# A change to a kernel

A Trainium2 kernel in raw Bass. Each change is traced through the code before it is run; then its result is given, and at the end why.

## The inputs

From the reference program:

~~~python
kernel_name = 'mk_adaln_d1_jaxref_r2_58bae6'
_drawn_inputs = setup_inputs
def setup_inputs(seed: int=0):
    np.random.seed(seed)
    _w = jnp.asarray
    def _L0_attn_setup():
        import jax, jax.numpy as jnp
        import numpy as np
        B, T, D, H = (4, 512, 512, 16)
        key = jax.random.key(seed)
        ks = jax.random.split(key, 7)
        x = jax.random.normal(ks[0], (B, T, D), dtype=jnp.float32)
        scale = 0.02
        Wq = jax.random.normal(ks[1], (D, D), dtype=jnp.float32) * scale
        Wk = jax.random.normal(ks[2], (D, D), dtype=jnp.float32) * scale
        Wv = jax.random.normal(ks[3], (D, D), dtype=jnp.float32) * scale
        bq = jax.random.normal(ks[4], (D,), dtype=jnp.float32) * scale
        bk = jax.random.normal(ks[5], (D,), dtype=jnp.float32) * scale
        bv = jax.random.normal(ks[6], (D,), dtype=jnp.float32) * scale
        temperature = jnp.ones((H, 1, 1), dtype=jnp.float32)
        return {'x': x, 'Wq': Wq, 'bq': bq, 'Wk': Wk, 'bk': bk, 'Wv': Wv, 'bv': bv, 'temperature': temperature}
    _L0_attn_in = _L0_attn_setup()
    def _L0_ffn_setup():
        import jax, jax.numpy as jnp
        import numpy as np
        CAPACITY_FACTOR = 0.5
        key = jax.random.key(seed)
        ks = jax.random.split(key, 5)
        B, S, D, F = (4, 2048, 512, 2048)
        scale_in = 1.0 / np.sqrt(D)
        scale_ff = 1.0 / np.sqrt(F)
        return {'hidden_states': jax.random.normal(ks[0], (B, S, D), dtype=jnp.float32), 'w_router': jax.random.normal(ks[1], (D,), dtype=jnp.float32) * scale_in, 'W1': jax.random.normal(ks[2], (D, F), dtype=jnp.float32) * scale_in, 'b1': jnp.zeros((F,), dtype=jnp.float32), 'W2': jax.random.normal(ks[3], (F, D), dtype=jnp.float32) * scale_ff, 'b2': jnp.zeros((D,), dtype=jnp.float32)}
    _L0_ffn_in = _L0_ffn_setup()
    _L0_c = _w((lambda *s: np.random.randn(*s).astype(np.float32) * 0.05)(8, 512))
    _L0_wmod = _w((lambda *s: np.random.randn(*s).astype(np.float32) * 0.05)(512, 6 * 512) * 512 ** (-0.5))
    _d = {'L0_attn_x': _L0_attn_in['x'], 'L0_attn_Wq': _L0_attn_in['Wq'], 'L0_attn_bq': _L0_attn_in['bq'], 'L0_attn_Wk': _L0_attn_in['Wk'], 'L0_attn_bk': _L0_attn_in['bk'], 'L0_attn_Wv': _L0_attn_in['Wv'], 'L0_attn_bv': _L0_attn_in['bv'], 'L0_attn_temperature': _L0_attn_in['temperature'], 'L0_ffn_w_router': _L0_ffn_in['w_router'], 'L0_ffn_W1': _L0_ffn_in['W1'], 'L0_ffn_b1': _L0_ffn_in['b1'], 'L0_ffn_W2': _L0_ffn_in['W2'], 'L0_ffn_b2': _L0_ffn_in['b2'], 'L0_c': _L0_c, 'L0_wmod': _L0_wmod}
    _x0 = _d['L0_attn_x']
    _d['L0_attn_x'] = jax.random.normal(jax.random.fold_in(jax.random.key(seed), 1), (8, 1024, 512), dtype=_x0.dtype)
    del _x0
    return _d
def setup_inputs(seed=0):
    import zlib
    import numpy as np
    out = dict(_drawn_inputs(seed))
    spreads = {'L0_attn_temperature': (1.0, 0.6), 'L0_ffn_b1': (0.0, 0.8), 'L0_ffn_b2': (0.0, 0.711)}
    factors = {'L0_attn_Wq': 6.634,
     'L0_attn_bq': 8.0,
     'L0_attn_Wk': 7.442,
     'L0_attn_bk': 8.0,
     'L0_attn_Wv': 7.631,
     'L0_attn_bv': 8.0}
    for name, (base, spread) in spreads.items():
        noise = np.random.default_rng([zlib.crc32(name.encode()), seed]).standard_normal(out[name].shape)
        drawn = base * np.exp(spread * noise) if base else spread * noise
        out[name] = jnp.asarray(drawn.astype(out[name].dtype))
    for name, factor in factors.items():
        out[name] = (out[name] * factor).astype(out[name].dtype)
    return out
~~~

## The kernel

This version passes the check below. Parts that the changes do not touch are left out, as marked.

~~~python
from contextlib import ExitStack
import concourse.bass as bass
from concourse import mybir
P = 128
B, T, D = 8, 1024, 512
H = 16
DH = D // H
F = 2048
KEEP = T // 2
CC = D // P
FC = F // P
HG = P // DH
TG = HG * DH * 2
SUBS = 2
PAIRS = SUBS * (T // P)
GB = T // TG
NG = B * GB
NQ = T // P
WS = 64.0
# ... lines 20 to 23 left out
GATE_MIN = 0.25
# ... lines 25 to 35 left out
        def sb(name, shape, dt=F32):
            return ctx.enter_context(nc.sbuf_tensor(name, shape, dt))
        def sem(name):
            return ctx.enter_context(nc.semaphore(name))
# ... lines 40 to 42 left out
        self.earlier = sb("earlier", [P, P], BF16)
# ... lines 44 to 49 left out
        self.before = sb("before", [P, TB])
# ... lines 51 to 79 left out
def find_slots(nc, dve, r, tokens_b, count):
# ... lines 81 to 88 left out
    nc.vector.scalar_tensor_tensor(out=r.slot[:], in0=r.rank[:], scalar=r.first[:, 0:1], in1=r.drop[:],
                                   op0=ALU.add, op1=ALU.add).then_inc(r.s_slot, 1)
    nc.vector.tensor_scalar(r.first[:], r.first[:], float(KEEP), None, ALU.add).then_inc(r.s_rank, 1)
# ... lines 92 to 96 left out
def block_phases(nc, x, w_qkv, b_qkv, temperature, w_router, w_ffn, c, w_mod, out, h_rows, mod_rows, sel_rows, score_rows, r):
    scores = r.scores
    Wq, Wk, Wv = w_qkv
    bq, bk, bv = b_qkv
    W1, b1, W2, b2 = w_ffn
# ... lines 102 to 106 left out
    with ExitStack() as ctx:
        def sb(name, shape, dt):
            return ctx.enter_context(nc.sbuf_tensor(name, shape, dt))
        def pb(name, shape):
            return ctx.enter_context(nc.psum_tensor(name, shape, F32))
        def sem(name):
            return ctx.enter_context(nc.semaphore(name))
        W_LEN, H_LEN, S_LEN, KV_LEN = 2 * CC * D, 2 * CC * 2 * P, 2 * HG * 2 * D, 4 * D
        room1 = sb("room1", [P, 2 * CC * F], F16)
        room2 = sb("room2", [P, 2 * FC * D], F16)
        room3 = sb("room3", [P, 2, CC, D], F32)
        assert 3 * W_LEN + 2 * H_LEN == 2 * CC * F and S_LEN + 4 * KV_LEN == 2 * FC * D
        wq16, wk16, wv16 = (room1[:, i * W_LEN:(i + 1) * W_LEN].rearrange("p (z c n) -> p z c n", z=2, c=CC) for i in range(3))
        ident = sb("ident", [P, P], F32)
        bq_col = sb("bq_col", [P, CC], F32)
# ... lines 122 to 127 stand in the diff
        mod_now = sb("mod_now", [P, 2 * CC], F32)
        rows = sb("rows", [P, 4, D], F32)
        minus_half = sb("minus_half", [P, 2], F32)
        warm = sb("warm", [P, 1], F32)
        xt = [room3[:, (i + 1) // 2, 2 * ((i + 1) % 2):2 * ((i + 1) % 2) + 2, :] for i in range(3)] + [sb("xt3", [P, SUBS, D], F32)]
        xhat = room3[:, 0, 0:2, :]
        stats1 = sb("stats1", [P, SUBS, 6], F32)
        mv1 = sb("mv1", [P, SUBS, 2], F32)
        var1 = sb("var1", [P, SUBS], F32)
        nmean1 = sb("nmean1", [P, SUBS], F32)
        rstd1 = sb("rstd1", [P, SUBS], F32)
        hT16 = [room1[:, 3 * W_LEN + i * H_LEN:3 * W_LEN + (i + 1) * H_LEN].rearrange("p (a c n) -> p a c n", a=2, c=CC) for i in range(2)]
        k16, v16 = (room2[:, S_LEN + i * KV_LEN:S_LEN + (i + 1) * KV_LEN].rearrange("p (a n) -> p a n", a=2) for i in range(2))
        hT32 = room2[:, S_LEN + 2 * KV_LEN:S_LEN + 3 * KV_LEN].bitcast(F32).rearrange("p (c n) -> p c n", c=CC)
        kv32 = [room2[:, S_LEN + 3 * KV_LEN + i * 2 * D:S_LEN + 3 * KV_LEN + (i + 1) * 2 * D].bitcast(F32) for i in range(2)]
        stacks = [room2[:, 0:S_LEN].rearrange("p (k h n) -> p k h n", k=2, h=HG), sb("stacks1", [P, 2, HG, 2 * D], F16)]
        qT = [sb(f"qT{i}", [P, CC, 2 * P], F32) for i in range(2)]
        qn = sb("qn", [P, 2, 2, 2, DH], F32)
# ... lines 146 to 149 left out
        x2 = [sb(f"x2_{i}", [P, SUBS, D], F32) for i in range(2)]
        stats2 = sb("stats2", [P, SUBS, 6], F32)
        mv2 = sb("mv2", [P, SUBS, 2], F32)
        var2 = sb("var2", [P, SUBS], F32)
        nmean2 = sb("nmean2", [P, SUBS], F32)
        rstd2 = sb("rstd2", [P, SUBS], F32)
# ... lines 156 to 166 stand in the diff
        w1_16 = room1[:].rearrange("p (z c n) -> p z c n", z=2, c=CC)
        w2_16 = room2[:].rearrange("p (z f n) -> p z f n", z=2, f=FC)
        stage = room3
        b1_col = sb("b1_col", [P, FC], F32)
# ... lines 171 to 174 left out
        f_hi0 = qT[0][:].rearrange("p c n -> p (c n)").bitcast(F16).rearrange("p (c n) -> p c n", c=CC)
# ... lines 176 to 178 left out
        hs = [k_bias[:], late[:, 2 * CC * KEEP:].bitcast(F32).rearrange("p (k n) -> p k n", k=KT)]
# ... lines 180 to 190 left out
        s_b = sem("s_b")
# ... lines 192 to 208 left out
        acc_out = sem("acc_out")
        y_gb = sem("y_gb")
        y_w = sem("y_w")
# ... lines 212 to 217 stand in the diff
        s_x = [sem(f"s_x{i}") for i in range(4)]
        s_ga = sem("s_ga")
        s_rows = sem("s_rows")
        s_modst = sem("s_modst")
        s_stk = [[[sem(f"s_stk{k}{i}{s}") for s in range(SUBS)] for i in range(2)] for k in range(2)]
        s_st = [sem(f"s_st{i}") for i in range(2)]
        s_id = sem("s_id")
        s_idle = sem("s_idle")
        s_const = sem("s_const")
# ... lines 227 to 243 stand in the diff
        s_bn1 = sem("s_bn1")
        s_agg1 = sem("s_agg1")
        s_var1 = sem("s_var1")
        s_r1 = sem("s_r1")
        s_xhat = sem("s_xhat")
# ... lines 249 to 251 left out
        s_ht = sem("s_ht")
        kv_pe = sem("kv_pe")
        kv_evac = sem("kv_evac")
# ... lines 255 to 258 left out
        q_evac = sem("q_evac")
# ... lines 260 to 265 left out
        acc_free = sem("acc_free")
# ... lines 267 to 276 left out
        wm_stage = [probs[:, 2 * j:2 * j + 2, :].rearrange("p a (b n) -> p (a b) n", n=D) for j in range(4)]
        wm_stage += [stacks[1][:, j].bitcast(F32).rearrange("p a n -> p (a n)").rearrange("p (c n) -> p c n", c=CC) for j in range(2)]
        w_stage = [stacks[0][:, j].bitcast(F32).rearrange("p a n -> p (a n)").rearrange("p (c n) -> p c n", c=CC) for j in range(2)]
        w_stage += [hbuf[:].rearrange("p a b n -> p (a b) n")]
        bk_stage = kv32[1]
# ... lines 282 to 308 left out
            for par in range(2):
                body(B // 2 - 1, par, False, par == 1, True)
        def n_of(bb, par, per, off):
# ... lines 312 to 319 stand in the diff
                sp.sem_inc(s_st[i], 16)
            sp.dma_start(c_sb[:], c).then_inc(s_c, 16)
            def load_x(i, n):
                for h2 in range(2):
# ... lines 324 to 356 stand in the diff
            def store_rows(n, par):
                for h2 in range(2):
                    for t in range(2):
# ... lines 360 to 370 stand in the diff
            def store_scores(k):
                with nc.allow_non_contiguous_dma(reason="4 byte scores, a few thousand in all"):
                    sp.dma_start(score_rows[k].rearrange("(t p) -> p t", p=P), scores[:, bass.ds(k * TB + 2, TB)]).then_inc(s_sc, 16)
            def load_scores(bat):
                sp.dma_start(r.srow[:], score_rows[bat].partition_broadcast(P)).then_inc(r.s_srow, 16)
            def load_kept(bb, par):
                with nc.allow_non_contiguous_dma(reason="number and weight of 512 tokens"):
                    sp.wait_ge(r.s_sel, n_of(bb, par, 16 * TB, 16 * TB))
                    sp.dma_start(kept[:, par], sel_b[bb * 2 + par]).then_inc(s_kept[par], 16)
            def load_weights(j):
                k = j // 2
                if j % 2 == 0:
                    src = W1[:, k * D:(k + 1) * D].rearrange("(c p) n -> p c n", p=P)
                else:
                    src = W2[k * 4 * P:(k + 1) * 4 * P, :].rearrange("(k p) n -> p k n", p=P)
                if j >= 2:
                    sp.wait_ge(w_lo, j - 1)
                sp.dma_start(stage[:, j % 2], src).then_inc(s_stage[j], 16)
            def body(b, last):
# ... lines 390 to 392 left out
                for g in range(GB):
                    if g == 0:
                        sp.wait_ge(acc_free, b * (GB * SUBS) + 2)
                        sp.dma_start(rows[:, 0, :], mod_rows[b, 0].partition_broadcast(P)).then_inc(s_ga, 16)
# ... lines 397 to 437 left out
            def ffn(bb, par, first, last, peeled):
                sp.wait_ge(y_done, n_of(bb, par, KT, 0) + 1)
                sp.dma_start(gb_row[:, par], mod_rows[bb * 2 + par, 3].partition_broadcast(P)).then_inc(s_gb[par], 16)
# ... lines 441 to 451 left out
        def _(pe):
            def scores_of(b, g, p, h2):
                v = ring_at(p, h2)
                hq, i = 2 * (p // NQ) + h2, p % NQ
                pe.wait_ge(slot_free, freed(b, g, v))
                for half in range(2):
                    mm = nc.tensor.matmul(slot(g, v)[:, half * D:(half + 1) * D],
# ... lines 459 to 479 stand in the diff
                        yield
                mm.then_inc(q_pe, 1)
            def transposes(dst):
                for cc in range(CC):
                    for s in range(SUBS):
                        mm = nc.tensor.transpose(dst[:, (cc * SUBS + s) * P:(cc * SUBS + s + 1) * P],
                                                 xhat[:, s, cc * P:(cc + 1) * P], ident[:])
                mm.then_inc(t_pe, 1)
            def whole(piece):
                for _ in piece:
                    pass
            def products(p):
                i = p % NQ
                for h2 in range(2):
                    for half in range(2):
                        at = DH * (2 * h2 + half)
                        mm = nc.tensor.matmul(acc[at:at + DH, :], qn[:, (p // 2) % 2, p % 2, h2, :],
                                              probs[:, (2 * p + h2) % PROBS, half * D:(half + 1) * D],
# ... lines 498 to 546 stand in the diff
                    pe.wait_ge(s_gh[par], bb * (16 * KT) + 16 * KT)
                for kt in range(KT):
                    mm = nc.tensor.transpose(dst[:, kt * P:(kt + 1) * P], hs[par][:, kt, cc * P:(cc + 1) * P], ident[:])
                mm.then_inc(ft_pe, 1)
            def body(b, last):
                for g in range(GB):
# ... lines 553 to 556 left out
                    for p in range(PAIRS):
# ... lines 558 to 562 left out
                        if p in (LAG, LAG + NQ):
                            pe.wait_ge(acc_free, b * (GB * SUBS) + g * SUBS + (p - LAG) // NQ + 2)
                        products((p - LAG) % PAIRS).then_inc(pv_done, 1)
                        scores_of(b, g, p, 1)
                        if end:
                            if p in KEPT_AT:
                                cc = KEPT_AT.index(p)
                                if cc == 0:
                                    pe.wait_ge(q_evac, 2 * NG)
# ... lines 572 to 574 left out
                        elif p < 12:
                            if p % 3 == 0:
                                if p == 0:
                                    pe.wait_ge(s_ht, b * GB + g + 2)
                                    pe.wait_ge(q_evac, n2)
# ... lines 580 to 606 left out
            def ff1(bb, par, f):
# ... lines 608 to 611 left out
                for t, (cc, a, z) in enumerate(terms):
                    mm = nc.tensor.matmul(ff[f % 2], w1_16[:, z, cc, f * P:(f + 1) * P], fT16[par][a][:, cc, :],
                                          start=(t == 0), stop=(t == len(terms) - 1))
                mm.then_inc(ff1_pe, 1)
            def ff2_of(bb, par, f):
# ... lines 617 to 621 left out
                for kt in range(KT):
                    for t, (a, z) in enumerate(((0, 0), (0, 1), (1, 0))):
                        mm = nc.tensor.matmul(ff2[kt], g16[:, f % 2, a, kt * P:(kt + 1) * P], w2_16[:, z, f, :],
                                              start=(f == 0 and t == 0), stop=(f == FC - 1 and t == 2))
                mm.then_inc(ff2_pe, 1)
            def ffn(bb, par, first, last, peeled):
# ... lines 628 to 630 left out
                for f in range(FC):
# ... lines 632 to 634 left out
                    if not last and f >= FC - CC:
                        cc, nb, npar = f - (FC - CC), bb + (par == 1), 1 - par
                        if first and cc == 1:
                            pe.wait_ge(acc_free, 2 * NG + 1)
# ... lines 639 to 641 left out
                ff2_of(bb, par, FC - 1)
            batches(pe, ffn)
        @block.scalar
# ... lines 645 to 657 stand in the diff
                for cc in range(CC):
                    a = nc.scalar.activation(hT32[:, cc, :].rearrange("q (t h d) -> q h t d", t=2, h=HG),
# ... lines 660 to 670 stand in the diff
                u = 2 * p + h2
                act.wait_ge(max_done, unit_no(b, g, u))
                if h2 == 0:
                    act.wait_ge(pv_done, pair_no(b, g, p))
                nc.scalar.activation(probs[:, u % PROBS, :], slot(g, ring_at(p, h2)), ACT.Exp,
                                     bias=nmax[:, u % PROBS:u % PROBS + 1],
# ... lines 677 to 690 stand in the diff
                if j % 2 == 0:
                    dst = w1_16[:, 0, :, k * D:(k + 1) * D]
                else:
                    dst = w2_16[:, 0, 4 * k:4 * (k + 1), :]
                nc.scalar.activation(dst, stage[:, j % 2], ACT.Identity, scale=WS).then_inc(w_hi, 1)
            def kept_high(bb, par, cc, src):
                act.wait_ge(ft_pe, n_of(bb, par, CC, cc + 1))
                nc.scalar.activation(fT16[par][0][:, cc, :], src, ACT.Identity).then_inc(ft_hi, 1)
            def body(b, last):
                for g in range(GB):
# ... lines 701 to 703 left out
                    for p in range(PAIRS):
# ... lines 705 to 709 left out
                        if last and g == 1 and p == 0:
                            act.wait_ge(s_dot, 2 * (NG - 3))
                            nc.scalar.activation(r.e_neg[:, 0:LAST * TB], scores[:, 2:2 + LAST * TB], ACT.Exp, scale=-1.0).then_inc(s_exps, 1)
# ... lines 713 to 735 left out
            def ffn(bb, par, first, last, peeled):
                for f in range(FC):
                    act.wait_ge(g_split, n_of(bb, par, FC, f + 1))
                    act.wait_ge(ff1_pe, n_of(bb, par, FC, f + 1))
                    nc.scalar.activation(g32[:, f % 2, :], ff[f % 2], ACT.Gelu_apprx_tanh, bias=b1_col[:, f:f + 1],
                                         scale=1.0 / WS).then_inc(gelu_done, 1)
# ... lines 742 to 747 left out
                    if first and f == 6:
                        act.wait_ge(s_dot, 2 * NG + 2)
                        nc.scalar.activation(r.e_neg[:, LAST * TB:], scores[:, 2 + LAST * TB:], ACT.Exp, scale=-1.0).then_inc(s_exps, 1)
# ... lines 751 to 759 left out
            act.wait_ge(s_b, 16)
            batches(act, ffn)
        @block.vector
        def _(dve):
# ... lines 764 to 770 left out
            dve.sem_inc(g_split, 2)
            nc.vector.memset(rsum[:], 1.0)
            nc.vector.memset(qT[1][:], 0.0)
# ... lines 774 to 786 stand in the diff
            def stats_of_x(buf, s, loads):
                dve.wait_ge(s_x[buf], loads)
                nc.vector.bn_stats(stats1[:, s, :], xt[buf][:, s, :]).then_inc(s_bn1, 1)
            def aggregate(count):
                wait_alone(s_bn1, count * 2)
                for s in range(SUBS):
                    st = nc.vector.bn_aggr(mv1[:, s, :], stats1[:, s, :])
                st.then_inc(s_agg1, 1)
# ... lines 795 to 848 stand in the diff
                                               accum_out=scores[:, bass.ds(b * (2 * GB) + 2 * g + s, 1)]).then_inc(s_dot, 1)
            def gated(b, g, s):
# ... lines 851 to 853 left out
                nc.vector.tensor_tensor(x2[g % 2][:, s, :], acc[:], rows[:, 0, :], ALU.mult).then_inc(acc_free, 1)
            def stats_of_x2(b, g, s):
                dve.wait_ge(x2_done, b * GB + g + 1)
                nc.vector.bn_stats(stats2[:, s, :], x2[(g + 1) % 2][:, s, :]).then_inc(s_bn2, 1)
            def aggregate2(b, g):
                wait_alone(s_bn2, b * (2 * GB) + 2 * (g + 1))
                for s in range(SUBS):
                    st = nc.vector.bn_aggr(mv2[:, s, :], stats2[:, s, :])
                st.then_inc(s_agg2, 1)
            def q_over_sums(b, g, quad):
# ... lines 864 to 866 left out
                nc.vector.reciprocal(rinv[:, par, :], rsum[:, par, :]).then_inc(inv_done, 1)
                if quad == 0:
                    dve.wait_ge(q_evac, b * (2 * GB) + 2 * (g + 1))
                dve.wait_ge(inv_done, b * (GB * PAIRS // 2) + g * (PAIRS // 2) + quad + 2)
                at = (i // CC) * P + s * 2 * DH
                nc.vector.tensor_tensor(
                    qn[:, par], qT[g % 2][:, i % CC:i % CC + 2, at:at + 2 * DH].rearrange("p c (h j) -> p c h j", j=DH),
                    rinv[:, par, :].rearrange("p (c h) -> p c h", c=2).unsqueeze(3).broadcast_to([P, 2, 2, DH]),
                    ALU.mult).then_inc(qn_done, 1)
            dve.wait_ge(s_xhat, 2)
# ... lines 877 to 882 stand in the diff
                dve.wait_ge(s_exps, count)
                nc.vector.tensor_scalar(r.e_neg[:, part], r.e_neg[:, part], 1.0, None, ALU.add).then_inc(s_tok, 1)
                dve.wait_ge(s_tok, 2 * count)
                nc.vector.reciprocal(r.tokens[:, part, 1], r.e_neg[:, part]).then_inc(s_tok, 1)
            def low_part(j):
                k = j // 2
                dve.wait_ge(w_hi, j + 1)
                if j % 2 == 0:
                    hi, lo = (w1_16[:, z, :, k * D:(k + 1) * D] for z in range(2))
                else:
                    hi, lo = (w2_16[:, z, 4 * k:4 * (k + 1), :] for z in range(2))
                nc.vector.scalar_tensor_tensor(out=lo, in0=stage[:, j % 2], scalar=WS, in1=hi, op0=ALU.mult,
# ... lines 895 to 898 left out
            def kept_low(bb, par, cc, src):
                dve.wait_ge(ft_hi, n_of(bb, par, CC, cc + 1))
                nc.vector.tensor_tensor(fT16[par][1][:, cc, :], src, fT16[par][0][:, cc, :], ALU.subtract).then_inc(ft_lo, 1)
# ... lines 902 to 1052 left out
        def _(pool):
# ... lines 1054 to 1061 left out
            for j in range(P // DH):
# ... lines 1063 to 1065 left out
                part = r.earlier[rows_j].rearrange("q (h t d) -> q h t d", h=2, t=2)
# ... lines 1067 to 1076 left out
            def normed(dst, src, mv, var, nmean, rstd, s_agg, s_var, s_r, s_out, count):
                wait_alone(s_agg, count)
                nc.gpsimd.tensor_scalar(nmean[:], mv[:, :, 0], -1.0, None, ALU.mult)
                nc.gpsimd.tensor_scalar(var[:], mv[:, :, 1], EPS, None, ALU.add).then_inc(s_var, 1)
# ... lines 1081 to 1086 left out
            def split_hT(par, count, evacuated):
                wait_alone(*evacuated)
                nc.gpsimd.tensor_scalar(hT16[par][:, 0], hT32[:], 1.0, 1.0, ALU.mult, ALU.mult).then_inc(s_hi, 1)
                pool.wait_ge(s_hi, count)
                nc.gpsimd.tensor_tensor(hT16[par][:, 1], hT32[:], hT16[par][:, 0], ALU.subtract).then_inc(s_ht, 1)
            def split_kv(g, kk, count):
                dst = (k16, v16)[kk // 2][:, :, (kk % 2) * D:(kk % 2 + 1) * D]
                row = k_bias[:, g, :] if kk < 2 else v_bias[:]
                pool.wait_ge(kv_evac, count)
                nc.gpsimd.tensor_tensor(kv32[kk % 2][:], kv32[kk % 2][:], row, ALU.add).then_inc(kv_bias, 1)
                wait_alone(kv_bias, count)
                nc.gpsimd.tensor_scalar(dst[:, 0], kv32[kk % 2][:], 1.0, 1.0, ALU.mult, ALU.mult).then_inc(kv_hi, 1)
                pool.wait_ge(kv_hi, count)
                nc.gpsimd.tensor_tensor(dst[:, 1], kv32[kk % 2][:], dst[:, 0], ALU.subtract).then_inc(kv_split, 1)
            def normed_x(i, count):
                normed(xhat, xt[i], mv1, var1, nmean1, rstd1, s_agg1, s_var1, s_r1, s_xhat, count)
# ... lines 1103 to 1112 stand in the diff
                x2_b = x2[(g + 1) % 2]
                pool.wait_ge(acc_free, b * (GB * SUBS) + g * SUBS + 2)
                nc.gpsimd.tensor_tensor(x2_b[:], x2_b[:], xt[(g + 3) % 4][:], ALU.add).then_inc(x2_done, 1)
            def normed_before(b, g):
                par = (g + 1) % 2
                pool.wait_ge(s_st[par], b * (128 * GB // 2) + 128 * (g // 2) + 16)
                normed(hbuf[:, par], x2[par], mv2, var2, nmean2, rstd2, s_agg2, s_var2, s_r2, s_xh2, b * GB + g + 1)
            def times_row(dst, a, row, op, done):
                nc.gpsimd.tensor_tensor(dst, a, rows[:, row:row + 1, :].broadcast_to([P, SUBS, D]), op).then_inc(s_hm, 1)
                pool.wait_ge(s_hm, done)
            def h_times(b, g):
                h = hbuf[:, (g + 1) % 2]
# ... lines 1125 to 1134 left out
            def base_plus(b, g):
                par = (g + 1) % 2
                nc.gpsimd.tensor_tensor(base[:, par], base[:, par], x2[par][:], ALU.add).then_inc(post_done, 1)
            def behind_qn(b, g, j):
                wait_alone(qn_done, b * (GB * PAIRS // 2) + g * (PAIRS // 2) + j + 2)
            pool.wait_ge(s_modst, 16)
# ... lines 1141 to 1232 left out
def bass_adaln_block(nc, x, Wq, bq, Wk, bk, Wv, bv, temperature, w_router, W1, b1, W2, b2, c, wmod, out):
    h_rows = nc.dram_tensor("h_rows", (B * T, D), F32, kind="Internal").ap()
    mod_rows = nc.dram_tensor("mod_rows", (B, 4, D), F32, kind="Internal").ap()
# ... lines 1236 to 1258 left out
~~~

## The check

Each version is built for the chip and then run in the instruction-level simulator with its race detector on. The run must end, and the outputs must be finite and agree with the reference within bounds. A version can fail by a data race, a semaphore race, a deadlock, NaN or inf, wrong values, a read of memory that it has not written, or a refusal by the build. The simulator fills memory that was never written with NaN and refuses most reads of bytes that still belong to an earlier tile.

## Change 1, to the kernel above

~~~diff
--- before.py
+++ after.py
@@ -122,6 +122,7 @@
         k_bias = sb("k_bias", [P, GB, D], F32)
         v_bias = sb("v_bias", [P, D], F32)
         router_row = sb("router_row", [P, D], F32)
+        temp_all = sb("temp_all", [P, H], F32)
         temp_col = sb("temp_col", [P, GB], F32)
         tempw_col = sb("tempw_col", [P, GB], F32)
         mod_table = sb("mod_table", [P, B + 1, 2 * CC], F32)
@@ -156,11 +157,13 @@
         hbuf = sb("hbuf", [P, 2, SUBS, D], F32)
         base = sb("base", [P, 2, SUBS, D], F32)
         dot_out = sb("dot_out", [P, 2, D], BF16)
-        c_sb, c_e = x2[0][0:B, 0], x2[0][0:B, 1]
+        c_sb = x2[0][0:B, 0]
+        c_exp = sb("c_exp", [P, CC, B], F32)
         cT = sb("cT", [P, CC, B], F32)
-        mod_b = base[0:B].rearrange("b i p d -> b (i p) d")
-        mod_t = qT[0][0:B].rearrange("b (i c) n -> b i (c n)", i=2)
-        sign, size = hbuf[0:B, 0, 0], hbuf[0:B, 0, 1]
+        mod_c = sb("mod_c", [P, CC, B, 4], F32)
+        sign = sb("sign", [P, CC, B], F32)
+        size = sb("size", [P, CC, B], F32)
+        mod_b = base[0:4 * B, 0, 0]
         acc = pb("acc", [P, D])
         sc = pb("sc", [P, SLOTS, 2 * D])
         pj = pb("pj", [P, D])
@@ -212,6 +215,7 @@
         y_done = sem("y_done")
         s_out = [sem(f"s_out{i}") for i in range(2)]
         s_c = sem("s_c")
+        s_bk = sem("s_bk")
         s_in = sem("s_in")
         s_w = [sem(f"s_w{i}") for i in range(3)]
         s_wm = [sem(f"s_wm{i}") for i in range(6)]
@@ -227,17 +231,16 @@
         s_v = sem("s_v")
         s_wsplit = sem("s_wsplit")
         s_ce = sem("s_ce")
-        s_silu = sem("s_silu")
         s_ct = sem("s_ct")
         s_ctc = sem("s_ctc")
         s_mod = sem("s_mod")
-        s_modc = sem("s_modc")
+        s_modg = sem("s_modg")
         s_modv = sem("s_modv")
-        s_mt = sem("s_mt")
         s_zero = sem("s_zero")
         s_sc = sem("s_sc")
         s_exps = sem("s_exps")
         s_tok = sem("s_tok")
+        s_temp = sem("s_temp")
         s_bias = sem("s_bias")
         s_table = sem("s_table")
         s_now = sem("s_now")
@@ -312,8 +315,10 @@
             return bb * (2 * per) + (per * par + off)
         def only(per, off):
             return off
-        def mod_bank(j):
-            return sc[0:B, j // 2, (j % 2) * D:(j % 2 + 1) * D]
+        mod_cols = sc[:, 0, 0:6 * CC * B].rearrange("p (j c b) -> p j c b", j=6, c=CC)
+        mod_rows_ps = sc[0:4 * B, 1, 0:D]
+        kv_first = [pj[:], sc[:, 1, 0:D], sc[:, 1, D:2 * D], acc[:]]
+        q_first = [pj[:], acc[:]]
         @block.sync
         def _(sp):
             for i in range(2):
@@ -324,33 +329,32 @@
                     for t in range(2):
                         at = DH * (2 * h2 + t)
                         sp.dma_start(xt[i][at:at + DH], x_g[n, h2, t]).then_inc(s_x[i], 16)
-            load_x(0, 0)
             def stage_mod(j):
                 m = MOD_ORDER[j]
                 sp.dma_start(wm_stage[j], w_mod[:, m * D:(m + 1) * D].rearrange("(c p) n -> p c n", p=P)).then_inc(s_wm[j], 16)
+            def stage_w(k, w):
+                sp.dma_start(w_stage[k], w.rearrange("(c p) n -> p c n", p=P)).then_inc(s_w[k], 16)
+            load_x(0, 0)
             stage_mod(0)
             stage_mod(1)
-            for k, w in enumerate((Wk, Wv)):
-                sp.dma_start(w_stage[k], w.rearrange("(c p) n -> p c n", p=P)).then_inc(s_w[k], 16)
-            sp.dma_start(bk_stage, bk.partition_broadcast(P)).then_inc(s_in, 16)
+            sp.dma_start(bk_stage, bk.partition_broadcast(P)).then_inc(s_bk, 16)
+            sp.dma_start(temp_all[:], temperature.rearrange("h a b -> (h a b)").partition_broadcast(P)).then_inc(s_bk, 16)
+            stage_w(0, Wk)
+            load_x(1, 1)
+            stage_mod(2)
+            stage_w(1, Wv)
             sp.dma_start(v_bias[:], bv.partition_broadcast(P)).then_inc(s_in, 16)
-            sp.dma_start(router_row[:], w_router.partition_broadcast(P)).then_inc(s_in, 16)
-            with nc.allow_non_contiguous_dma(reason="512 biases and 16 temperatures, once"):
+            with nc.allow_non_contiguous_dma(reason="512 biases, once"):
                 sp.dma_start(bq_col[:], bq.rearrange("(c p) -> p c", p=P)).then_inc(s_in, 16)
-                sp.dma_start(b1_col[:], b1.rearrange("(f p) -> p f", p=P)).then_inc(s_b, 16)
-                t_hq = temperature.rearrange("(g q) a b -> q (g a b)", q=HG)
-                for hq in range(HG):
-                    sp.dma_start(temp_col[DH * hq:DH * (hq + 1), :], t_hq[hq].partition_broadcast(DH)).then_inc(s_in, 16)
-            stage_mod(2)
-            sp.dma_start(w_stage[2], Wq.rearrange("(c p) n -> p c n", p=P)).then_inc(s_w[2], 16)
-            load_x(1, 1)
+            stage_w(2, Wq)
+            load_x(2, 2)
             for j in range(3, 6):
                 stage_mod(j)
-            load_x(2, 2)
-            def replicate(m_par, k, split_count):
+            sp.dma_start(router_row[:], w_router.partition_broadcast(P)).then_inc(s_in, 16)
+            def replicate(m_par, k, split_count, heads=range(HG)):
                 src, parts = ((k16, (0, 0, 1, 1)), (v16, (0, 1, 0, 1)))[k]
                 sp.wait_ge(kv_split, split_count)
-                for hq in range(HG):
+                for hq in heads:
                     for blk in range(P // DH):
                         sp.dma_start(stacks[m_par][DH * blk:DH * (blk + 1), k, hq, :],
                                      src[DH * hq:DH * (hq + 1), parts[blk], :]).then_inc(s_stk[k][m_par][hq // 2], 16)
@@ -360,11 +364,14 @@
                         at = DH * (2 * h2 + t)
                         sp.dma_start(h_g[n, h2, t], hbuf[at:at + DH, par]).then_inc(s_st[par], 16)
                         sp.dma_start(out_g[n, h2, t], base[at:at + DH, par]).then_inc(s_st[par], 16)
-            sp.wait_ge(s_wsplit, 6)
-            replicate(0, 0, 2)
-            replicate(0, 1, 4)
+            sp.wait_ge(s_wsplit, 4)
+            for heads in (range(0, HG // 2), range(HG // 2, HG)):
+                replicate(0, 0, 2, heads)
+                replicate(0, 1, 4, heads)
             sp.wait_ge(s_modv, 1)
-            sp.dma_start(mod_rows, mod_b).then_inc(s_modst, 16)
+            sp.dma_start(mod_rows.rearrange("b r n -> (b r) n"), mod_b).then_inc(s_modst, 16)
+            with nc.allow_non_contiguous_dma(reason="2048 biases, once"):
+                sp.dma_start(b1_col[:], b1.rearrange("(f p) -> p f", p=P)).then_inc(s_b, 16)
             sp.wait_ge(s_modst, 16)
             def number(e):
                 return e if isinstance(e, int) else sp.snap(e)
@@ -459,21 +466,21 @@
                                           stacks[g % 2][:, 0, hq, i * P:(i + 1) * P],
                                           stacks[g % 2][:, 1, hq, half * D:(half + 1) * D], start=True, stop=True)
                 mm.then_inc(score_pe, 1)
-            def kv_slice(par, kk):
+            def kv_slice(par, kk, dst=pj[:]):
                 w, p = (wk16, wv16)[kk // 2], kk % 2
                 terms = [(cc, a, z) for cc in range(CC) for a, z in ((0, 0), (1, 0), (0, 1))]
                 for t, (cc, a, z) in enumerate(terms):
-                    mm = nc.tensor.matmul(pj[:], hT16[par][:, a, cc, p * P:(p + 1) * P], w[:, z, cc, :],
+                    mm = nc.tensor.matmul(dst, hT16[par][:, a, cc, p * P:(p + 1) * P], w[:, z, cc, :],
                                           start=(t == 0), stop=(t == len(terms) - 1))
                     if t in (3, 7):
                         yield
                 mm.then_inc(kv_pe, 1)
-            def q_slice(par, s):
+            def q_slice(par, s, dst=pj[:]):
                 for ci in range(2):
                     co = 2 * s + ci
                     terms = [(cc, a, z) for cc in range(CC) for a, z in ((0, 0), (1, 0), (0, 1))]
                     for t, (cc, a, z) in enumerate(terms):
-                        mm = nc.tensor.matmul(pj[:, ci * 2 * P:(ci + 1) * 2 * P],
+                        mm = nc.tensor.matmul(dst[:, ci * 2 * P:(ci + 1) * 2 * P],
                                               wq16[:, z, cc, co * P:(co + 1) * P], hT16[par][:, a, cc, :],
                                               start=(t == 0), stop=(t == len(terms) - 1))
                     if ci == 0:
@@ -498,49 +505,50 @@
                                               start=(i == 0), stop=(i == NQ - 1))
                 return mm
             pe.wait_ge(s_id, 2)
-            pe.wait_ge(s_silu, 1)
+            pe.wait_ge(s_c, 16)
             for cc in range(CC):
-                mm = nc.tensor.transpose(pj[:, cc * B:(cc + 1) * B], c_e[:, cc * P:(cc + 1) * P], ident[0:B, 0:B])
+                mm = nc.tensor.transpose(pj[:, cc * B:(cc + 1) * B], c_sb[:, cc * P:(cc + 1) * P], ident[0:B, 0:B])
             mm.then_inc(s_ct, 1)
-            pe.wait_ge(s_ctc, 1)
             def modulate(j):
                 pe.wait_ge(s_wm[j], 16)
                 for cc in range(CC):
-                    mm = nc.tensor.matmul(mod_bank(j % 4), cT[:, cc, :], wm_stage[j][:, cc, :], start=(cc == 0), stop=(cc == CC - 1))
+                    for ci in range(CC):
+                        mm = nc.tensor.matmul(mod_cols[:, j, cc], wm_stage[j][:, ci, cc * P:(cc + 1) * P], cT[:, ci, :],
+                                              start=(ci == 0), stop=(ci == CC - 1))
                 mm.then_inc(s_mod, 1)
+            def keys_or_values(kk):
+                if kk % 2 == 0:
+                    pe.wait_ge(s_wsplit, 2 + kk)
+                whole(kv_slice(0, kk, kv_first[kk]))
+            pe.wait_ge(s_ctc, 1)
             modulate(0)
             modulate(1)
-            pe.wait_ge(s_mt, 1)
-            for k in range(2 * CC):
-                src = mod_t[:, k // CC, (k % CC) * P:(k % CC + 1) * P]
-                mm = nc.tensor.transpose(pj[:, k * B:(k + 1) * B], src, ident[0:B, 0:B])
-            mm.then_inc(s_ct, 1)
             pe.wait_ge(s_xhat, 1)
             transposes(sc[:, 2, :])
+            pe.wait_ge(s_ht, 1)
+            keys_or_values(0)
+            keys_or_values(1)
             modulate(2)
-            pe.wait_ge(s_ht, 1)
-            pe.wait_ge(s_table, 1)
-            for kk in range(4):
-                if kk % 2 == 0:
-                    pe.wait_ge(s_wsplit, 2 + kk)
-                if kk >= 1:
-                    pe.wait_ge(kv_evac, kk)
-                whole(kv_slice(0, kk))
-                if kk < 3:
-                    modulate(3 + kk)
+            keys_or_values(2)
+            pe.wait_ge(acc_free, 1)
+            keys_or_values(3)
             pe.wait_ge(t_evac, 1)
             pe.wait_ge(s_xhat, 2)
             transposes(sc[:, 2, :])
+            for j in range(3, 6):
+                modulate(j)
             pe.wait_ge(kv_evac, 4)
             pe.wait_ge(s_wsplit, 6)
-            whole(q_slice(0, 0))
-            pe.wait_ge(q_evac, 1)
-            whole(q_slice(0, 1))
+            whole(q_slice(0, 0, q_first[0]))
+            pe.wait_ge(s_v, 10)
+            for cc in range(CC):
+                mm = nc.tensor.transpose(mod_rows_ps[:, cc * P:(cc + 1) * P], mod_c[:, cc].rearrange("p b r -> p (b r)"), ident[:])
+            mm.then_inc(s_ct, 1)
+            whole(q_slice(0, 1, q_first[1]))
             pe.wait_ge(q_evac, 2)
             pe.wait_ge(t_evac, 2)
-            pe.wait_ge(s_modc, 1)
+            pe.wait_ge(s_modv, 1)
             pe.wait_ge(qn_done, 1)
-            pe.wait_ge(acc_free, 1)
             products(NQ)
             def transpose_kept(bb, par, cc, dst):
                 if cc == 0:
@@ -645,13 +653,13 @@
         def _(act):
             act.wait_ge(s_const, 1)
             nc.scalar.activation(warm[:], warm[:], ACT.Exp).then_inc(slot_free, SLOTS)
-            act.wait_ge(s_c, 16)
-            nc.scalar.activation(c_e[:], c_sb[:], ACT.Exp, scale=-1.0).then_inc(s_ce, 1)
-            def evac_kv(g, kk, count, free):
+            act.wait_ge(s_ct, 1)
+            nc.scalar.activation(c_exp[:], pj[:, 0:CC * B].rearrange("p (c b) -> p c b", c=CC), ACT.Exp, scale=-1.0).then_inc(s_ce, 1)
+            def evac_kv(g, kk, count, free, src=pj[:]):
                 act.wait_ge(kv_pe, count)
                 if free is not None:
                     act.wait_ge(kv_split, free)
-                nc.scalar.activation(kv32[kk % 2][:], pj[:], ACT.Identity,
+                nc.scalar.activation(kv32[kk % 2][:], src, ACT.Identity,
                                      scale=tempw_col[:, g:g + 1] if kk < 2 else 1.0 / WS).then_inc(kv_evac, 1)
             def evac_t(src, count):
                 act.wait_ge(t_pe, count)
@@ -660,11 +668,11 @@
                                              src[:, cc * 2 * P:(cc + 1) * 2 * P].rearrange("q (h t d) -> q h t d", t=2, h=HG),
                                              ACT.Identity, bias=mod_now[:, CC + cc:CC + cc + 1], scale=mod_now[:, cc:cc + 1])
                 return a
-            def evac_q(par, s, count):
+            def evac_q(par, s, count, src=pj[:]):
                 act.wait_ge(q_pe, count)
                 for ci in range(2):
                     cc = 2 * s + ci
-                    a = nc.scalar.activation(qT[par][:, cc, :], pj[:, ci * 2 * P:(ci + 1) * 2 * P], ACT.Identity,
+                    a = nc.scalar.activation(qT[par][:, cc, :], src[:, ci * 2 * P:(ci + 1) * 2 * P], ACT.Identity,
                                              bias=bq_col[:, cc:cc + 1], scale=1.0 / WS)
                 a.then_inc(q_evac, 1)
             def exp_unit(b, g, p, h2, entries=1):
@@ -677,14 +685,14 @@
                                      accum_out=rsum[:, (u // 4) % 2, u % 4:u % 4 + 1]).then_inc(slot_free, entries)
             act.wait_ge(s_now, 1)
             evac_t(sc[:, 2, :], 1).then_inc(t_evac, 1)
-            act.wait_ge(s_in, 8 * 16)
             act.wait_ge(s_bias, 2)
             for kk in range(4):
-                evac_kv(0, kk, kk + 1, kk - 1 if kk >= 2 else None)
+                evac_kv(0, kk, kk + 1, kk - 1 if kk >= 2 else None, kv_first[kk])
             act.wait_ge(s_ht, 1)
             evac_t(sc[:, 2, :], 2).then_inc(t_evac, 1)
-            evac_q(0, 0, 1)
-            evac_q(0, 1, 2)
+            act.wait_ge(s_in, 3 * 16)
+            for i in range(2):
+                evac_q(0, i, i + 1, q_first[i])
             def high_part(j):
                 k = j // 2
                 act.wait_ge(s_stage[j], 16)
@@ -774,13 +782,11 @@
             nc.vector.memset(qn[:], 0.0).then_inc(qn_done, 1)
             nc.vector.memset(acc[:], 0.0).then_inc(acc_free, 1)
             dve.wait_ge(s_ce, 1)
-            nc.vector.tensor_scalar(mod_t[:, 0, :], c_e[:], 1.0, None, ALU.add).then_inc(s_v, 1)
+            nc.vector.tensor_scalar(c_exp[:], c_exp[:], 1.0, None, ALU.add).then_inc(s_v, 1)
             dve.wait_ge(s_v, 1)
-            nc.vector.reciprocal(mod_t[:, 1, :], mod_t[:, 0, :]).then_inc(s_v, 1)
+            nc.vector.reciprocal(c_exp[:], c_exp[:]).then_inc(s_v, 1)
             dve.wait_ge(s_v, 2)
-            nc.vector.tensor_tensor(c_e[:], c_sb[:], mod_t[:, 1, :], ALU.mult).then_inc(s_silu, 1)
-            dve.wait_ge(s_ct, 1)
-            nc.vector.tensor_copy(cT[:], pj[:, 0:CC * B].rearrange("p (c b) -> p c b", b=B)).then_inc(s_ctc, 1)
+            nc.vector.tensor_tensor(cT[:], pj[:, 0:CC * B].rearrange("p (c b) -> p c b", c=CC), c_exp[:], ALU.mult).then_inc(s_ctc, 1)
             def wait_alone(s, count):
                 dve.wait_ge(s, count)
                 dve.sem_inc(s_idle, 1)
@@ -795,54 +801,62 @@
             for s in range(SUBS):
                 stats_of_x(0, s, 64)
             aggregate(1)
-            dve.wait_ge(s_mod, 1)
-            nc.vector.tensor_scalar(mod_t[:, 0, :], mod_bank(0), 1.0, None, ALU.add)
-            dve.wait_ge(s_mod, 2)
-            nc.vector.tensor_copy(mod_t[:, 1, :], mod_bank(1)).then_inc(s_mt, 1)
-            dve.wait_ge(s_ct, 2)
-            tab = pj[:, 0:2 * CC * B].rearrange("p (k b) -> p b k", b=B)
-            nc.vector.tensor_copy(mod_table[:, B, :], tab[:, B - 1, :])
-            nc.vector.tensor_copy(mod_now[:], tab[:, 0, :]).then_inc(s_now, 1)
-            nc.vector.tensor_copy(mod_table[:, 0:B, :], tab).then_inc(s_table, 1)
-            for k, (w16, st) in enumerate(zip((wk16, wv16, wq16), w_stage)):
+            for j, add in ((0, 1.0), (1, 0.0)):
+                dve.wait_ge(s_mod, j + 1)
+                last = nc.vector.tensor_scalar(mod_now[:, j * CC:(j + 1) * CC], mod_cols[:, j, :, 0], add, None, ALU.add)
+            last.then_inc(s_now, 1)
+            for j, add in ((0, 1.0), (1, 0.0)):
+                part = slice(j * CC, (j + 1) * CC)
+                nc.vector.tensor_scalar(mod_table[:, B, part], mod_cols[:, j, :, B - 1], add, None, ALU.add)
+                last = nc.vector.tensor_scalar(mod_table[:, 0:B, part].rearrange("p b c -> p c b"), mod_cols[:, j], add, None, ALU.add)
+            last.then_inc(s_table, 1)
+            def split_w(k, w16):
                 dve.wait_ge(s_w[k], 16)
-                nc.vector.tensor_scalar(w16[:, 0], st, WS, None, ALU.mult).then_inc(s_wsplit, 1)
+                nc.vector.tensor_scalar(w16[:, 0], w_stage[k], WS, None, ALU.mult).then_inc(s_wsplit, 1)
                 dve.wait_ge(s_wsplit, 2 * k + 1)
-                nc.vector.scalar_tensor_tensor(out=w16[:, 1], in0=st, scalar=WS, in1=w16[:, 0],
+                nc.vector.scalar_tensor_tensor(out=w16[:, 1], in0=w_stage[k], scalar=WS, in1=w16[:, 0],
                                                op0=ALU.mult, op1=ALU.subtract).then_inc(s_wsplit, 1)
-                if k == 0:
-                    dve.wait_ge(s_in, 8 * 16)
-                    nc.vector.tensor_scalar(tempw_col[:], temp_col[:], 1.0 / WS, None, ALU.mult).then_inc(s_bias, 1)
-                    for g in range(GB):
-                        last = nc.vector.tensor_scalar(k_bias[:, g, :], bk_stage, temp_col[:, g:g + 1], None, ALU.mult)
-                    last.then_inc(s_bias, 1)
+            split_w(0, wk16)
+            dve.wait_ge(s_bk, 2 * 16)
+            for hq in range(HG):
+                part = slice(DH * hq, DH * (hq + 1))
+                last = nc.vector.tensor_copy(temp_col[part], temp_all[part].rearrange("p (g q) -> p q g", q=HG)[:, hq])
+            last.then_inc(s_temp, 1)
+            dve.wait_ge(s_temp, 1)
+            nc.vector.tensor_scalar(tempw_col[:], temp_col[:], 1.0 / WS, None, ALU.mult).then_inc(s_bias, 1)
+            for g in range(GB):
+                last = nc.vector.tensor_scalar(k_bias[:, g, :], bk_stage, temp_col[:, g:g + 1], None, ALU.mult)
+            last.then_inc(s_bias, 1)
+            dve.wait_ge(s_xhat, 1)
+            for s in range(SUBS):
+                stats_of_x(1, s, 64)
+            aggregate(2)
+            split_w(1, wv16)
+            split_w(2, wq16)
             def row_max(b, g, p, h2):
                 u = 2 * p + h2
                 dve.wait_ge(score_pe, unit_no(b, g, u))
                 nc.vector.tensor_reduce(nmax[:, u % PROBS:u % PROBS + 1], slot(g, ring_at(p, h2)), AX.X, ALU.max,
                                         negate=True).then_inc(max_done, 1)
-            dve.wait_ge(s_xhat, 1)
-            for s in range(SUBS):
-                stats_of_x(1, s, 64)
-            aggregate(2)
-            for k, (row, add) in enumerate(((0, 0.0), (2, 0.0), (1, 1.0), (3, 0.0))):
-                dve.wait_ge(s_mod, k + 3)
-                last = nc.vector.tensor_scalar(mod_b[:, row, :], mod_bank((k + 2) % 4), add, None, ALU.add)
-            last.then_inc(s_modc, 1)
-            dve.wait_ge(s_modc, 1)
+            for j, row, add in ((2, 0, 0.0), (3, 2, 0.0), (4, 1, 1.0), (5, 3, 0.0)):
+                dve.wait_ge(s_mod, j + 1)
+                last = nc.vector.tensor_scalar(mod_c[:, :, :, row], mod_cols[:, j], add, None, ALU.add)
+            last.then_inc(s_modg, 1)
+            dve.wait_ge(s_modg, 1)
             v = 2
             for row in (0, 3):
-                gate = mod_b[:, row, :]
-                nc.vector.tensor_scalar(sign, gate, 0.0, 2.0, ALU.is_ge, ALU.mult).then_inc(s_v, 1)
-                nc.vector.scalar_tensor_tensor(out=size, in0=gate, scalar=-1.0, in1=gate, op0=ALU.mult, op1=ALU.max).then_inc(s_v, 1)
+                gate = mod_c[:, :, :, row]
+                nc.vector.tensor_scalar(sign[:], gate, 0.0, 2.0, ALU.is_ge, ALU.mult).then_inc(s_v, 1)
+                nc.vector.scalar_tensor_tensor(out=size[:], in0=gate, scalar=-1.0, in1=gate, op0=ALU.mult, op1=ALU.max).then_inc(s_v, 1)
                 dve.wait_ge(s_v, v + 2)
-                nc.vector.tensor_scalar(sign, sign, -1.0, None, ALU.add).then_inc(s_v, 1)
+                nc.vector.tensor_scalar(sign[:], sign[:], -1.0, None, ALU.add).then_inc(s_v, 1)
                 dve.wait_ge(s_v, v + 3)
-                nc.vector.scalar_tensor_tensor(out=gate, in0=size, scalar=GATE_MIN, in1=sign,
+                nc.vector.scalar_tensor_tensor(out=gate, in0=size[:], scalar=GATE_MIN, in1=sign[:],
                                                op0=ALU.max, op1=ALU.mult).then_inc(s_v, 1)
                 dve.wait_ge(s_v, v + 4)
                 v += 4
-            nc.vector.tensor_copy(size, sign).then_inc(s_modv, 1)
+            dve.wait_ge(s_ct, 2)
+            nc.vector.tensor_copy(mod_b, mod_rows_ps).then_inc(s_modv, 1)
             def dot_router(s, b, g):
                 nc.vector.scalar_tensor_tensor(out=dot_out[:, s], in0=hbuf[:, (g + 1) % 2, s, :], scalar=1.0, in1=router_row[:],
                                                op0=ALU.mult, op1=ALU.mult,
@@ -877,6 +891,7 @@
             for s in range(SUBS):
                 stats_of_x(2, s, 64)
             aggregate(3)
+            dve.wait_ge(s_in, 3 * 16)
             dve.wait_ge(r.s_const, 2)
             nc.vector.tensor_copy(r.tokens[:, :, 0], r.tok_i[:]).then_inc(s_tok, 1)
             def weights(part, count):
@@ -1103,10 +1118,11 @@
             normed_x(0, 1)
             split_hT(0, 1, (t_evac, 1))
             pool.wait_ge(t_pe, 1)
-            pool.wait_ge(s_wsplit, 6)
             normed_x(1, 2)
             pool.wait_ge(s_bias, 2)
             for kk in range(4):
+                if kk == 2:
+                    pool.wait_ge(s_in, 3 * 16)
                 split_kv(0, kk, kk + 1)
             split_hT(1, 2, (t_evac, 2))
             def residual(b, g):
~~~

### Trace

1. The hunks, in order.
- Allocations: `temp_all`, `c_exp`, `mod_c`, `sign`, `size` are new SBUF; `c_e` and `mod_t` go; `mod_b` becomes `base[0:32,0,0]`.
- Semaphores: `s_bk`, `s_modg`, `s_temp` added; `s_silu`, `s_modc`, `s_mt` removed.
- PSUM: `mod_cols` is 192 columns of `sc[:,0]`; `mod_rows_ps` is `sc[0:32,1,0:512]`; `kv_first` and `q_first` add `sc[:,1]` halves and `acc` to `pj`.
- Sync: loads reordered, `s_in` total now 3, replicate split by heads, `b1_col` later.
- Tensor: transposed modulation, new prologue order.
- Scalar: exp from `pj`, sources by list.
- Vector: silu, table, temperature, weight split and gates rewritten.
- Pool: the `s_wsplit` 6 wait goes; an `s_in` wait appears at `kk == 2`.

2. Silu chain. PE transposes `c_sb` after `s_c` 16 and posts `s_ct` 1. ACT reads `pj` after `s_ct` 1 and posts `s_ce`. DVE adds one (`s_v` 1), inverts (`s_v` 2), then multiplies `pj` by `c_exp` into `cT` and posts `s_ctc`. Both readers of `pj` are ordered through `s_ce`. PE first rewrites `pj` in `keys_or_values(0)`, behind `s_ctc` 1. This chain is ordered.

3. Modulation shapes. The stationary operand is `wm_stage[j][:, ci, cc*P:(cc+1)*P]`, 128x128; the moving one is `cT[:, ci, :]`, 128x8. The output is 128x8 at column (4j+cc)*8, so j=0 covers columns 0–31, j=1 32–63, j=5 160–191. The byte ranges are disjoint. Each accumulation group runs to its end before the next starts, so the clearing of written bits by a later `start` harms no open sum: the data stay.

4. Which bank holds these columns? `sc` is `[P, SLOTS, 2 * D]` in fp32, so a slot is 4096 bytes, two banks. Columns 0–191 are 768 bytes, all in the first bank of slot 0. The removed `mod_bank(j)` gave `sc[0:B, j // 2, (j % 2) * D:...]`, one 2 KiB bank for each of j = 0..3. All six now share one bank, over all four quadrants.

5. Is DVE's reading of j=0 ordered against PE's writing of j=1? PE issues `modulate(0)` then `modulate(1)`; the only wait between them is `pe.wait_ge(s_wm[1], 16)`, a DMA count. DVE does `dve.wait_ge(s_mod, 1)` and then reads `mod_cols[:, 0, :, 0]`. `s_mod` 1 is met when modulate(0) ends, just as PE may begin the sixteen matmuls of modulate(1). No line makes PE wait for that read. So PE writes and DVE reads the same bank, same quadrants, with nothing between them. The Trainium skill's PSUM page says that TensorE writing and VectorE reading one bank and quadrant at once collide, even at disjoint columns, and asks for semaphores by bank.

6. Later trips. After `s_mod` 2 DVE writes `mod_now`, posts `s_now`, then reads j=0 and j=1 again for `mod_table`, ending at `s_table`. PE's former `pe.wait_ge(s_table, 1)` is removed. Before modulate(2), PE waits `s_xhat` 1, `s_ht` 1 and `s_wsplit` 2. `s_wsplit` comes from `split_w(0, ...)`, issued after the table reads on the same queue, so modulate(2) is in effect behind them. At the gates, `s_mod` 4 lets DVE read j=3 while PE goes straight on in `for j in range(3, 6): modulate(j)`, with only `s_wm` waits. The reads of j=2, 3 and 4 can therefore overlap writes of j=3, 4 and 5.

7. Key and value banks. kk=0 goes to `pj`, kk=1 and 2 to the two banks of slot 1, kk=3 to `acc` behind `acc_free` 1, the memset. ACT evacuates each after its own `kv_pe` count. `q_first` reuses `pj` and `acc` behind `kv_evac` 4; `products(NQ)` follows `q_evac` 2. Distinct banks here, each closed by its count.

8. Gate counts. `s_v` stands at 2; row 0 brings it to 6, row 3 to 10. PE waits `s_v` 10 and transposes `mod_c[:, cc]`, 128x32, to 32x128. `s_ct` 2 lets DVE copy 32x512 to `mod_b`; the row index is b*4+r, as `mod_rows.rearrange("b r n -> (b r) n")` wants. `mod_rows_ps` reuses kk=1's bank after `kv_evac` 4. Rows 1 and 2 precede `s_modg`.

9. Temperature. `temp_all` and `bk_stage` each add 16 to `s_bk`, and DVE waits 32. Head g*4+q is read as `"p (g q) -> p q g"` at partitions 32q, giving 32x4, the old layout. `k_bias` uses `temp_col` after `s_temp` 1.

10. Staging overlaps. Does replicate overwrite unsplit weights? `w_stage[0]` and `[1]` lie in `stacks[0]`, and `s_wsplit` 4 covers both; `w_stage[2]` is `hbuf`, outside it. `wm_stage[4]` and `[5]` lie in `stacks[1]`; Sync waits `s_modv`, hence `s_mod` 6, before the later group loop.

11. Could it hang? DVE's `s_mod` 6 needs PE past `s_xhat` 2, which needs `aggregate(2)`, earlier on DVE. PE's `s_v` 10 needs DVE only through `s_mod` 6, already issued. Pool's `s_in` 48 needs three unblocked loads. ACT's `s_bias` 2 needs `split_w(0)` and the temperatures. No cycle appears. The Pool's lost `s_wsplit` wait leaves `normed_x(1, 2)` behind `t_pe` 1 and `s_agg1` 2, which protect `xhat` and `mv1`.

12. Weighing. Values, counts and shapes close. The open fault is the single bank of `mod_cols`: the DVE read after `s_mod` 1 against modulate(1), repeated for j=3..5. Nothing orders these pairs on any schedule, though the byte ranges differ, so detection depends on the race being judged by bank. The forecast is a PSUM bank conflict at the first modulation read.

Verdict before the run: it fails with a data race (chance of passing: 32 in 100).

### Result

The version failed with a data race.

~~~text
PsumBankConflict: PSUM bank conflict (core 0): DVE READ(sc) and the earlier PE WRITE(sc) both use PSUM bank 1, partitions 0-31, and nothing orders them: the earlier instruction is PE instruction #29 and engine DVE is only synchronized with PE instructions through #20.
Prior Instruction I-845 :  PE Matmult out=[dt.float32@sc_set+48:[[3072, 128], [1, 8]]] in=[dt.float32@cT_set:[[32, 128], [1, 8]], dt.float32@probs_set+2304:[[8192, 128], [1, 128]]] start_tensor_calc=True stop_tensor_calc=False tile_size=(128, 128) tile_position=(0, 0) 
Current Instruction I-8300 : DVE TensorScalarPtr wait:S[s_mod]>=1 out=[dt.float32@mod_now_set:[[8, 128], [1, 4]]] in=[dt.float32@sc_set:[[3072, 128], [8, 4]], 1] op0=AluOpType.add reverse0=False op1=AluOpType.bypass reverse1=False apply_transpose=False is_tensor_scalar_addr=False is_scalar_tensor_tensor=False is_tensor_tensor_scan=False negate_second_output=False 
~~~

## Trying a fix

Steps 5 and 6 found this fault. The message's DVE I-8300, waiting `s_mod` >= 1, reads `sc` bank 1; PE #29, I-845, writes column 48, thus j=1. DVE knows PE only through #20. Both read loops need the count of their last write: 2 and 6.

~~~diff
--- before.py
+++ after.py
@@ -802,6 +802,6 @@
                 stats_of_x(0, s, 64)
             aggregate(1)
+            dve.wait_ge(s_mod, 2)
             for j, add in ((0, 1.0), (1, 0.0)):
-                dve.wait_ge(s_mod, j + 1)
                 last = nc.vector.tensor_scalar(mod_now[:, j * CC:(j + 1) * CC], mod_cols[:, j, :, 0], add, None, ALU.add)
             last.then_inc(s_now, 1)
@@ -839,6 +839,6 @@
                 nc.vector.tensor_reduce(nmax[:, u % PROBS:u % PROBS + 1], slot(g, ring_at(p, h2)), AX.X, ALU.max,
                                         negate=True).then_inc(max_done, 1)
+            dve.wait_ge(s_mod, 6)
             for j, row, add in ((2, 0, 0.0), (3, 2, 0.0), (4, 1, 1.0), (5, 3, 0.0)):
-                dve.wait_ge(s_mod, j + 1)
                 last = nc.vector.tensor_scalar(mod_c[:, :, :, row], mod_cols[:, j], add, None, ALU.add)
             last.then_inc(s_modg, 1)
~~~

At count 2 PE has left the bank, and it returns in `modulate(2)` only after `s_wsplit` 2, which follows the table reads. At count 6 all modulation writes are over. Neither wait closes a cycle: `modulate(5)` needs DMA counts and `s_xhat` 2, whose `aggregate(2)` stands earlier on DVE. The remaining risk is a second fault in the rewritten prologue or in left-out lines, which the first race hid; the printed orders look closed, so a pass is likely. Chance of passing: 82 in 100.

The patched version passed the check.

The run confirms that the patch closes the reported race, which is the pair that `dve.wait_ge(s_mod, 2)` orders, and that no second fault or deadlock shows; the patched version was not run on a chip. It cures the fault, giving up the overlap of DVE's j = 0 read with `modulate(1)` and of its j = 2..4 reads with the later modulations. No run tested the `s_mod` 6 hunk alone. The printed code shows no further place to mend.

## Why change 1 failed

The rule that decides the case is the one in the Trainium skill's PSUM page: two engines on one bank and quadrant must be ordered, disjoint columns included. Before the change `mod_bank` gave j = 0 and j = 1 separate banks, so the read of one part did not meet the write of the next.

On a chip (not run) accesses that overlap in time would raise `PSUM_COLLISION`, and the read could return wrong data.

The trace in hindsight. Step 5 decided it, with step 4's count of one bank for all six results; both hold and rest on printed lines.

The doubt in step 12, whether the race is judged by bank, is settled: the message states the conflict by bank and partitions, while the columns in its two access patterns are disjoint. Step 6's second fault, DVE reading j = 2, 3 and 4 while PE writes j = 3, 4 and 5, follows from the code but no run names it; the patched version does not have it, because of `dve.wait_ge(s_mod, 6)`. Step 6 also found `modulate(2)` already behind the table reads through `s_wsplit`, and the patched version passed with no wait on `s_table` put back. The same run reported no fault in what steps 7 to 11 cover.

To carry over. When a change packs matmul results that had separate PSUM banks into one bank, check that each engine reading a finished part is ordered against the writes of every other part that touch the same quadrants, since disjoint columns do not help.
